# A change to a kernel

A Trainium2 kernel in Tile. Each change is traced through the code before it is run; then its result is given, and at the end why.

## The inputs

From the reference program:

~~~python
kernel_name = 'mk_conv_seq_d2_conv_nchw96_679cf8'
~~~

The reference program's inputs, by name, type and shape:

~~~text
x: float32 [32, 96, 56, 56]
L0_conv_conv_w: float32 [96, 1, 7, 7]
L0_conv_conv_b: float32 [96]
L0_conv_ln_g: float32 [96]
L0_conv_ln_b: float32 [96]
L0_conv_w1: float32 [96, 384]
L0_conv_b1: float32 [384]
L0_conv_w2: float32 [384, 96]
L0_conv_b2: float32 [96]
L0_conv_layer_scale: float32 [96, 1, 1]
L1_conv_conv_w: float32 [96, 1, 5, 5]
L1_conv_conv_b: float32 [96]
L1_conv_x_proj_w: float32 [14, 96]
L1_conv_dt_w: float32 [96, 6]
L1_conv_dt_b: float32 [96]
L1_conv_A_logs: float32 [96, 4]
L1_conv_Ds: float32 [96]
~~~

## The kernel

This version passes the check below.

~~~python
from contextlib import ExitStack
import concourse.bass as bass
import concourse.tile as tile
from concourse import mybir
from concourse._compat import with_exitstack
from concourse.masks import make_identity
F32 = mybir.dt.float32
AF = mybir.ActivationFunctionType
ALU = mybir.AluOpType
PSUM = bass.MemoryType.PSUM
DRAM = bass.MemoryType.DRAM
B, C, H, W = 32, 96, 56, 56
B2, BI = 2, 16
ROWS = B2 * H
COLS = BI * W
HALF = COLS // 2
L = H * W
F = 4 * C
N, R = 4, 6
K1, K2 = 7, 5
WP = 128
W2 = W // 2
MP = 64
P1, P2 = (K1 + 1) // 2, (K2 + 1) // 2
CH = 784
NI = 4
NCH = L // CH
BK = CH // 2
LN_EPS = 1e-5
EPS = 1e-9
RB = 4
CB = 32
DG = C // 3
NG = 3
@with_exitstack
def convnext_then_scan_kernel(
    ctx: ExitStack,
    tc: tile.TileContext,
    x: bass.AP,
    c1w: bass.AP,
    c1b: bass.AP,
    ln_g: bass.AP,
    ln_b: bass.AP,
    w1: bass.AP,
    b1: bass.AP,
    w2: bass.AP,
    b2: bass.AP,
    ls: bass.AP,
    c2w: bass.AP,
    c2b: bass.AP,
    xp: bass.AP,
    xpT: bass.AP,
    dtwT: bass.AP,
    dtb: bass.AP,
    alog: bass.AP,
    ds: bass.AP,
    out: bass.AP,
):
    nc = tc.nc
    const = ctx.enter_context(tc.tile_pool(name="const", bufs=1))
    dram = ctx.enter_context(tc.tile_pool(name="dram", bufs=1, space=DRAM))
    conv1_d = dram.tile([C, ROWS, COLS], F32, name="conv1_d")
    block_d = dram.tile([C, ROWS, COLS], F32, name="block_d")
    conv2_d = dram.tile([C, H, B * W], F32, name="conv2_d")
    du_d = dram.tile([B * NCH, C, 2 * CH], F32, name="du_d")
    rstd_d = dram.tile([ROWS, COLS], F32, name="rstd_d")
    taps1_d = dram.tile([C, 3 * WP * P1], F32, name="taps1_d")
    taps2_d = dram.tile([C, 3 * WP * P2], F32, name="taps2_d")
    def column(src, n, name):
        t = const.tile([n, 1], F32, name=name)
        nc.sync.dma_start(t, src.rearrange("(p o) -> p o", o=1))
        return t
    def across(src, parts, n, name):
        t = const.tile([parts, n], F32, name=name)
        nc.sync.dma_start(t, src.rearrange("(o n) -> o n", o=1).to_broadcast([parts, n]))
        return t
    ident = const.tile([128, 128], F32, name="ident")
    make_identity(nc, ident)
    eps_t = const.tile([128, 1], F32, name="eps_t")
    nc.gpsimd.memset(eps_t, LN_EPS)
    lift_t = const.tile([128, 2], F32, name="lift_t")
    nc.gpsimd.memset(lift_t[:, 0:1], -EPS)
    nc.gpsimd.memset(lift_t[:, 1:2], EPS)
    c1b_t = across(c1b, ROWS, C, "c1b_t")
    c2b_t = across(c2b, 128, C, "c2b_t")
    g_t = column(ln_g, C, "g_t")
    lnb_t = column(ln_b, C, "lnb_t")
    b2_t = column(b2, C, "b2_t")
    ls_t = column(ls, C, "ls_t")
    ls_b = across(ls, 128, C, "ls_b")
    dtb_t = column(dtb, C, "dtb_t")
    ds_t = column(ds, C, "ds_t")
    w1_t = const.tile([C, F], F32, name="w1_t")
    nc.sync.dma_start(w1_t, w1)
    b1_t = const.tile([128, 3], F32, name="b1_t")
    nc.sync.dma_start(b1_t, b1.rearrange("(f p) -> p f", p=128))
    w2_t = const.tile([128, 3, C], F32, name="w2_t")
    nc.sync.dma_start(w2_t, w2.rearrange("(f p) c -> p f c", p=128))
    xp_t = const.tile([R, C], F32, name="xp_t")
    nc.sync.dma_start(xp_t, xp[:R, :])
    xpT_t = const.tile([C, R + 2 * N], F32, name="xpT_t")
    nc.sync.dma_start(xpT_t, xpT)
    dtwT_t = const.tile([R, C], F32, name="dtwT_t")
    nc.sync.dma_start(dtwT_t, dtwT)
    a_t = const.tile([128, NG], F32, name="a_t")
    for g in range(NG):
        nc.sync.dma_start(
            a_t[:, g : g + 1],
            bass.AP(alog.tensor, alog.offset + g * DG, [[1, DG], [C, N], [1, 1]]),
        )
    w1r_t = const.tile([128, C // CB, F], F32, name="w1r_t")
    b1p_t = const.tile([128, 3], F32, name="b1p_t")
    b2r_t = const.tile([128, C // CB], F32, name="b2r_t")
    wd_t = const.tile([C, C], F32, name="wd_t")
    bcw_t = const.tile([C, 32], F32, name="bcw_t")
    pick_t = const.tile([128, 128], F32, name="pick_t")
    sel_t = const.tile([128, DG], F32, name="sel_t")
    dsm_t = const.tile([C, C], F32, name="dsm_t")
    with tc.tile_pool(name="prep", bufs=1) as prep, tc.tile_pool(
        name="prep_ps", bufs=1, space=PSUM
    ) as prep_ps:
        for taps_d, cw, k, flip in ((taps1_d, c1w, K1, False), (taps2_d, c2w, K2, True)):
            kt = prep.tile([C, k, k], F32, name=f"kt{k}")
            nc.sync.dma_start(kt, cw.rearrange("c (i j) -> c i j", j=k))
            pad = prep.tile([C, 3, WP, (k + 1) // 2], F32, name=f"pad{k}")
            nc.vector.memset(pad, 0.0)
            at = H - 1 - k // 2
            for i in range(3):
                for t in range((k + 1) // 2):
                    j = 2 * t + 1 - i
                    if j not in range(k):
                        continue
                    if flip:
                        for r in range(k):
                            nc.vector.tensor_copy(
                                pad[:, i, at + r, t : t + 1], kt[:, k - 1 - r, j : j + 1]
                            )
                    else:
                        nc.vector.tensor_copy(pad[:, i, at : at + k, t], kt[:, :, j])
            nc.sync.dma_start(taps_d, pad.rearrange("c d p t -> c (d p t)"))
        cen = prep.tile([C, C], F32, name="cen")
        nc.vector.tensor_scalar(cen, ident[:C, :C], -1.0 / C, None, ALU.add)
        w1g = prep.tile([C, F], F32, name="w1g")
        nc.vector.tensor_scalar(w1g, w1_t, g_t, None, ALU.mult)
        ps = prep_ps.tile([C, 512], F32, name="ps_w1")
        nc.tensor.matmul(ps[:, :F], lhsT=cen, rhs=w1g, start=True, stop=True)
        for i in range(RB):
            for d in range(C // CB):
                nc.vector.tensor_copy(
                    w1r_t[CB * i : CB * i + CB, d, :], ps[CB * d : CB * d + CB, :F]
                )
        ps = prep_ps.tile([128, 512], F32, name="ps_b1")
        for f in range(3):
            nc.tensor.matmul(
                ps[:, f : f + 1], lhsT=w1_t[:, f * 128 : (f + 1) * 128], rhs=lnb_t,
                start=True, stop=True,
            )
        nc.vector.tensor_add(b1p_t, ps[:, :3], b1_t)
        for f in range(3):
            nc.vector.tensor_mul(w2_t[:, f, :], w2_t[:, f, :], ls_b)
        b2p_t = prep.tile([C, 1], F32, name="b2p_t")
        nc.vector.tensor_mul(b2p_t, b2_t, ls_t)
        for i in range(RB):
            for d in range(C // CB):
                nc.vector.tensor_copy(
                    b2r_t[CB * i : CB * i + CB, d : d + 1], b2p_t[CB * d : CB * d + CB]
                )
        ps = prep_ps.tile([C, 512], F32, name="ps_wd")
        nc.tensor.matmul(ps[:, :C], lhsT=xp_t, rhs=dtwT_t, start=True, stop=True)
        nc.vector.tensor_copy(wd_t, ps[:, :C])
        nc.vector.memset(bcw_t, 0.0)
        nc.vector.tensor_copy(bcw_t[:, : 2 * N], xpT_t[:, R:])
        nc.vector.memset(pick_t, 0.0)
        for k in range(4):
            rows = slice(32 * k, 32 * k + 2 * N)
            at = 32 * k + (k // 2) * N
            nc.vector.tensor_copy(
                pick_t[rows].rearrange("p (d n) -> p d n", n=N),
                ident[rows, at : at + N].rearrange("p (o n) -> p o n", o=1).to_broadcast(
                    [2 * N, DG, N]
                ),
            )
        nc.vector.tensor_reduce(
            sel_t, ident.rearrange("p (d n) -> p d n", n=N), mybir.AxisListType.X, ALU.add
        )
        nc.vector.tensor_scalar(dsm_t, ident[:C, :C], ds_t, None, ALU.mult)
        nc.scalar.activation(a_t, a_t, AF.Exp)
        nc.vector.tensor_scalar(a_t, a_t, -1.0, None, ALU.mult)
    def toeplitz(taps_d, wt, k, c, m):
        n = (k + 1) // 2
        for s in range(2):
            taps = bass.AP(
                taps_d.tensor, taps_d.offset + (c * 3 + 1 - s) * WP * n,
                [[n, H], [WP * n, 2], [1, m * n]],
            )
            nc.sync.dma_start(wt[MP * s : MP * s + H], taps)
        return wt.rearrange("p o m -> p (o m)").rearrange("p (q t) -> p t q", t=n)
    KR = MP + H
    PQ = HALF
    def two(t):
        return t.rearrange("p (s q) -> p s q", s=2)
    with tc.tile_pool(name="c1", bufs=3) as pool, tc.tile_pool(
        name="c1k", bufs=1
    ) as keep, tc.tile_pool(name="c1_ps", bufs=4, space=PSUM) as psum:
        wts = [keep.tile([128, 2, H * P1], F32, name=f"wt1_{i}") for i in range(3)]
        xqs = [keep.tile([128, B2, BI, W2 + 3], F32, name=f"xq_{i}") for i in range(3)]
        for t in wts + xqs:
            nc.vector.memset(t, 0.0)
        first = keep.tile([ROWS, COLS], F32, name="first")
        acc1 = keep.tile([ROWS, COLS], F32, name="acc1")
        acc2 = keep.tile([ROWS, COLS], F32, name="acc2")
        nc.vector.memset(acc1, 0.0)
        nc.vector.memset(acc2, 0.0)
        def by_row(d, s):
            return d[:, s * PQ : (s + 1) * PQ].rearrange("(j m) q -> m j q", j=B2)
        for c in range(C):
            wv = toeplitz(taps1_d, wts[c % 3], K1, c, H)
            xt = pool.tile([128, COLS], F32, name=f"xt1_{c}", tag="xt")
            for j in range(B2):
                nc.sync.dma_start(xt[MP * j : MP * j + H], x[c, j * H : (j + 1) * H])
            xq = xqs[c % 3]
            for j in range(B2):
                xv = xt[MP * j : MP * j + H].rearrange("p (i r s) -> p s i r", i=BI, s=2)
                if j:
                    nc.vector.tensor_copy(xq[:H, j, :, 2 : W2 + 2], xv[:, 1])
                    nc.scalar.copy(xq[MP:KR, j, :, 1 : W2 + 1], xv[:, 0])
                else:
                    nc.gpsimd.tensor_copy(xq[:H, j, :, 2 : W2 + 2], xv[:, 1])
                    nc.scalar.copy(xq[MP:KR, j, :, 1 : W2 + 1], xv[:, 0])
            ps = psum.tile([ROWS, B2, 512], F32, name=f"ps1_{c}", tag="ps")
            for t in range(P1):
                for j in range(B2):
                    nc.tensor.matmul(
                        ps[:, j, :PQ].rearrange("p (i r) -> p i r", i=BI),
                        lhsT=wv[:KR, t],
                        rhs=xq[:KR, j, :, t : t + W2],
                        start=(t == 0),
                        stop=(t == P1 - 1),
                    )
            ht = first if c == 0 else pool.tile([ROWS, COLS], F32, name=f"ht_{c}", tag="ht")
            nc.scalar.activation(
                two(ht), ps[:, :, :PQ], AF.Identity, bias=c1b_t[:, c : c + 1], scale=1.0
            )
            for s in range(2):
                nc.gpsimd.dma_start(by_row(conv1_d[c], s), two(ht)[s * H : (s + 1) * H])
            if c:
                dt = pool.tile([ROWS, COLS], F32, name=f"dt_{c}", tag="dt")
                nc.vector.tensor_sub(dt, ht, first)
                nc.vector.tensor_add(acc1, acc1, dt)
                nc.scalar.activation(dt, dt, AF.Square)
                nc.vector.tensor_add(acc2, acc2, dt)
        sq = keep.tile([ROWS, COLS], F32, name="sq")
        nc.vector.tensor_mul(sq, acc1, acc1)
        nc.vector.scalar_tensor_tensor(
            acc2, in0=sq, scalar=-1.0 / C, in1=acc2, op0=ALU.mult, op1=ALU.add
        )
        nc.vector.tensor_scalar(acc2, acc2, 1.0 / C, 0.0, ALU.mult, ALU.max)
        nc.scalar.activation(acc2, acc2, AF.Sqrt, bias=eps_t[:ROWS], scale=1.0)
        nc.vector.reciprocal(acc1, acc2)
        for s in range(2):
            nc.sync.dma_start(by_row(rstd_d, s), two(acc1)[s * H : (s + 1) * H])
    with tc.tile_pool(name="mlp", bufs=2) as pool, tc.tile_pool(
        name="mlp_h", bufs=3, space=PSUM
    ) as ps_h, tc.tile_pool(name="mlp_o", bufs=2, space=PSUM) as ps_o:
        pin = tc.keep_in_program_order
        blocks = C // CB
        rts: dict = {}
        hts: dict = {}
        xts: dict = {}
        gts: dict = {}
        ots: dict = {}
        def rows_of(d, row, b):
            return d[CB * b : CB * b + CB, row : row + RB, :].rearrange("c r q -> r c q")
        def load_rows(n):
            row = n * RB
            j, m = divmod(row, H)
            rt = pool.tile([128, COLS], F32, name=f"r_{n}", tag="r", bufs=3)
            rts[n] = rt
            nc.sync.dma_start(
                rt, bass.AP(rstd_d.tensor, rstd_d.offset + row * COLS, [[COLS, RB], [0, CB], [1, COLS]])
            )
            for d in range(blocks):
                ht = pool.tile([128, COLS], F32, name=f"h_{n}_{d}", tag="h", bufs=9)
                nc.sync.dma_start(ht, rows_of(conv1_d, row, d))
                hts[n, d] = ht
                xt = pool.tile([128, COLS], F32, name=f"x_{n}_{d}", tag="x", bufs=9)
                for i in range(RB):
                    nc.sync.dma_start(
                        xt[CB * i : CB * i + CB],
                        x[CB * d : CB * d + CB, j * H + H - 1 - m - i, :],
                    )
                xts[n, d] = xt
        def normalise(n, d):
            pin(nc.vector.tensor_mul(hts[n, d], hts[n, d], rts[n]))
        def hidden(n, s, f):
            phs = [
                ps_h.tile([128, 2, 512], F32, name=f"ph_{n}_{s}_{f}_{a}", tag="ph")
                for a in range(RB // 2)
            ]
            for d in range(blocks):
                for i in range(RB):
                    rows = slice(CB * i, CB * i + CB)
                    pin(nc.tensor.matmul(
                        phs[i // 2][:, i % 2, :HALF],
                        lhsT=w1r_t[rows, d, f * 128 : (f + 1) * 128],
                        rhs=hts[n, d][rows, s * HALF : (s + 1) * HALF],
                        start=(d == 0),
                        stop=(d == blocks - 1),
                        tile_position=(CB * i, 0),
                    ))
            for a, ph in enumerate(phs):
                gt = pool.tile([128, 2, HALF], F32, name=f"g_{n}_{s}_{f}_{a}", tag="g", bufs=15)
                nc.scalar.activation(
                    gt, ph[:, :, :HALF], AF.Gelu, bias=b1p_t[:, f : f + 1], scale=1.0
                )
                gts[n, s, f, a] = gt
        def result(n, s, d):
            po = ps_o.tile([128, 512], F32, name=f"po_{n}_{s}_{d}", tag="po")
            for f in range(3):
                for i in range(RB):
                    pin(nc.tensor.matmul(
                        po[CB * i : CB * i + CB, :HALF],
                        lhsT=w2_t[:, f, CB * d : CB * d + CB],
                        rhs=gts[n, s, f, i // 2][:, i % 2],
                        start=(f == 0),
                        stop=(f == 2),
                        tile_position=(0, CB * i),
                    ))
            if s == 0:
                ots[n, d] = pool.tile([128, COLS], F32, name=f"o_{n}_{d}", tag="o", bufs=5)
            ot = ots[n, d]
            pairs = "p (i r) -> p i r"
            pin(nc.vector.scalar_tensor_tensor(
                two(ot)[:, s].rearrange(pairs, i=BI),
                in0=po[:, :HALF].rearrange(pairs, i=BI),
                scalar=b2r_t[:, d : d + 1],
                in1=xts[n, d].rearrange("p (i r s) -> p s i r", i=BI, s=2)[:, s],
                op0=ALU.add,
                op1=ALU.add,
            ))
            if s == 1:
                nc.gpsimd.dma_start(rows_of(block_d, n * RB, d), ot)
        groups = ROWS // RB
        parts = groups * 2
        load_rows(0)
        load_rows(1)
        for d in range(blocks):
            normalise(0, d)
        for k in range(parts + 1):
            n = k // 2
            if k % 2 == 0 and n + 2 < groups:
                load_rows(n + 2)
            for f in range(3):
                if k < parts:
                    hidden(n, k % 2, f)
                if k:
                    result((k - 1) // 2, (k - 1) % 2, f)
                if k % 2 and n + 1 < groups:
                    normalise(n + 1, f)
    with tc.tile_pool(name="c2", bufs=3) as pool, tc.tile_pool(
        name="c2k", bufs=1
    ) as keep, tc.tile_pool(name="c2_ps", bufs=4, space=PSUM) as psum:
        wts = [keep.tile([128, 2, MP * P2], F32, name=f"wt2_{i}") for i in range(3)]
        xps = [keep.tile([128, B2, PQ], F32, name=f"xp2_{i}") for i in range(3)]
        for t in wts + xps:
            nc.vector.memset(t, 0.0)
        for c in range(C):
            wv = toeplitz(taps2_d, wts[c % 3], K2, c, MP)
            xt = xps[c % 3]
            for s in range(2):
                nc.sync.dma_start(xt[MP * s : MP * s + H], by_row(block_d[c], s))
            ps = psum.tile([128, B2, 512], F32, name=f"ps2_{c}", tag="ps")
            for i, t in enumerate((1, 0, 2)):
                lo, hi = max(0, 1 - t), W2 - max(0, t - 1)
                for j in range(B2):
                    nc.tensor.matmul(
                        ps[:, j, :PQ].rearrange("p (i r) -> p i r", i=BI)[:, :, lo:hi],
                        lhsT=wv[:KR, t],
                        rhs=xt[:KR, j].rearrange("p (i r) -> p i r", i=BI)[
                            :, :, lo + t - 1 : hi + t - 1
                        ],
                        start=(i == 0),
                        stop=(i == 2),
                    )
            st = pool.tile([H, B2, BI, W2, 2], F32, name=f"st_{c}", tag="st")
            for s in range(2):
                rows = slice(MP * s, MP * s + H)
                nc.scalar.activation(
                    st.rearrange("p j i r s -> p s j i r")[:, s],
                    ps[rows, :, :PQ].rearrange("p j (i r) -> p j i r", i=BI),
                    AF.Silu, bias=c2b_t[rows, c : c + 1], scale=1.0,
                )
            nc.gpsimd.dma_start(conv2_d[c], st.rearrange("p j i r s -> p (j i r s)"))
    with tc.tile_pool(name="sc", bufs=2) as pool, tc.tile_pool(
        name="sc_k", bufs=1, space=PSUM
    ) as ps_k, tc.tile_pool(name="sc_ps", bufs=2, space=PSUM) as ps_bc, tc.tile_pool(
        name="sc_y", bufs=1, space=PSUM
    ) as ps_y:
        pin = tc.keep_in_program_order
        pv = ps_k.tile([128, 1024], F32, name="pv")
        nc.vector.memset(pv, 0.0)
        zero = pv[:, 1023:1024].to_broadcast([128, CH])
        run = pv[:, :CH]
        steps = B * NCH
        units = steps * NG
        xts: dict = {}
        dus: dict = {}
        bns: dict = {}
        bts: dict = {}
        cts: dict = {}
        reps: dict = {}
        ready: dict = {}
        done: dict = {}
        pys: dict = {}
        pzs: dict = {}
        pks: dict = {}
        carry_p = pool.tile([128, NI * NG], F32, name="carry_p", bufs=1)
        carry_h = pool.tile([128, NI * NG], F32, name="carry_h", bufs=1)
        def place(k):
            p, i = divmod(k, NI)
            return p // NCH * NI + i, p % NCH
        def load(p):
            b, q = place(p * NI)
            hq = H // NCH
            xt = pool.tile([C, hq, NI * W], F32, name=f"xs_{p}", tag="xs", bufs=3)
            pin(nc.sync.dma_start(
                xt,
                conv2_d[:, q * hq : (q + 1) * hq, b * W : (b + NI) * W],
            ))
            xts[p] = xt
        def tokens(k, s):
            p, i = divmod(k, NI)
            hh = H // NCH // 2
            rows = slice(s * hh, (s + 1) * hh) if s is not None else slice(None)
            return xts[p][:, rows, i * W : (i + 1) * W]
        def half(ps, s):
            return ps[:, s, :BK].rearrange("p (h w) -> p h w", w=W)
        def product(ps, wt, k, start=True, stop=True):
            for s in range(2):
                pin(nc.tensor.matmul(
                    half(ps, s), lhsT=wt, rhs=tokens(k, s), start=start, stop=stop
                ))
        def delta_in(k):
            pzs[k] = ps_bc.tile([128, 2, 512], F32, name=f"pz_{k}", tag="bc")
            product(pzs[k][:C], wd_t, k)
        def delta(k):
            du = pool.tile([C, 2, CH], F32, name=f"du_{k}", tag="du", bufs=5)
            o, z = two(du[:, 0, :]), pzs.pop(k)[:C, :, :BK]
            pin(nc.scalar.activation(o, z, AF.Softplus, bias=dtb_t, scale=1.0))
            dus[k] = du
        def rows_bc(k):
            pn = ps_bc.tile([128, 2, 512], F32, name=f"pn_{k}", tag="bc")
            for i in range(4):
                pin(nc.tensor.matmul(
                    half(pn[32 * i : 32 * i + 32], 0), lhsT=bcw_t, rhs=tokens(k, i % 2),
                    start=True, stop=True, tile_position=(0, 32 * i),
                ))
            bn = pool.tile([128, BK], F32, name=f"bn_{k}", tag="bn", bufs=5)
            pin(nc.scalar.copy(bn, pn[:, 0, :BK]))
            bns[k] = bn
        def delta_x(k):
            d, u = (dus[k][:, i, :].rearrange("p (h w) -> p h w", w=W) for i in range(2))
            pin(nc.gpsimd.tensor_mul(u, d, tokens(k, None)))
            pin(nc.sync.dma_start(du_d[k], dus.pop(k).rearrange("p i t -> p (i t)")))
        def spread_bc_in(k):
            bn = bns.pop(k)
            pk = [ps_bc.tile([128, 2, 512], F32, name=f"pk_{k}_{i}", tag="bc") for i in range(2)]
            for i in range(4):
                rows = slice(32 * i, 32 * i + 2 * N)
                pin(nc.tensor.matmul(
                    pk[i // 2][:, i % 2, :BK], lhsT=pick_t[rows], rhs=bn[rows],
                    start=True, stop=True, tile_position=(32 * i, 0),
                ))
            pks[k] = pk
        def spread_bc(k):
            pk = pks.pop(k)
            bt = pool.tile([128, CH], F32, name=f"bt_{k}", tag="bt", bufs=2)
            ct = pool.tile([128, CH], F32, name=f"ct_{k}", tag="ct", bufs=3)
            pin(nc.scalar.copy(two(bt), pk[0][:, :, :BK]))
            pin(nc.scalar.copy(two(ct), pk[1][:, :, :BK]))
            bts[k], cts[k] = bt, ct
        def spread_du(i):
            k, g = divmod(i, NG)
            rep = pool.tile([128, 2, CH], F32, name=f"rep_{i}", tag="rep", bufs=4)
            du = du_d[k, g * DG : (g + 1) * DG, :]
            src = bass.AP(du.tensor, du.offset, [du.ap[0], [0, N], *du.ap[1:]])
            pin(nc.sync.dma_start(rep.rearrange("p i t -> p (i t)"), src))
            reps[i] = rep
        def decay(i):
            da = pool.tile([128, CH], F32, name=f"da_{i}", tag="da", bufs=5)
            g = i % NG
            pin(nc.scalar.activation(da, reps[i][:, 0, :], AF.Exp, scale=a_t[:, g : g + 1]))
            ready[i] = da
        def clamp(i):
            da = ready[i]
            pin(nc.scalar.activation(da, da, AF.Relu, bias=lift_t[:, 0:1], scale=1.0))
            pin(nc.scalar.activation(da, da, AF.Identity, bias=lift_t[:, 1:2], scale=1.0))
        def drive(i):
            ut = pool.tile([128, CH], F32, name=f"u_{i}", tag="u", bufs=5)
            pin(nc.gpsimd.tensor_mul(ut, reps.pop(i)[:, 1, :], bts[i // NG]))
            ready[i] = ready[i], ut
        def scan(i):
            k, g = divmod(i, NG)
            (b, q), col = place(k), k % NI * NG + g
            da, ut = ready.pop(i)
            pin(nc.vector.tensor_tensor_scan(
                run, da, zero, carry_p[:, col : col + 1] if q else 1.0 / EPS, ALU.mult, ALU.add
            ))
            if q < NCH - 1:
                pin(nc.vector.tensor_copy(carry_p[:, col : col + 1], run[:, CH - 1 : CH]))
            pin(nc.vector.scalar_tensor_tensor(
                run, in0=run, scalar=1.0, in1=ut, op0=ALU.min, op1=ALU.mult
            ))
            ht = pool.tile([128, CH], F32, name=f"hs_{i}", tag="hs", bufs=3)
            pin(nc.vector.tensor_tensor_scan(
                ht, da, run, carry_h[:, col : col + 1] if q else 0.0, ALU.mult, ALU.add
            ))
            done[i] = ht
        def weigh(i):
            k, g = divmod(i, NG)
            q, col = place(k)[1], k % NI * NG + g
            hc = pool.tile([128, CH], F32, name=f"hc_{i}", tag="hc", bufs=3)
            ht = done.pop(i)
            pin(nc.gpsimd.tensor_mul(hc, ht, cts[k]))
            if q < NCH - 1:
                pin(nc.gpsimd.tensor_copy(carry_h[:, col : col + 1], ht[:, CH - 1 : CH]))
            done[i] = hc
        def gather(i):
            k, g = divmod(i, NG)
            if g == 0:
                pys[k] = ps_y.tile([C, 2, 512], F32, name=f"py_{k}", tag="py")
                product(pys[k], dsm_t, k, stop=False)
            hc = done.pop(i)
            for s in range(2):
                pin(nc.tensor.matmul(
                    pys[k][g * DG : (g + 1) * DG, s, :BK], lhsT=sel_t,
                    rhs=hc[:, s * BK : (s + 1) * BK], start=False, stop=True,
                    tile_position=(0, g * DG),
                ))
        def store(k):
            b, q = place(k)
            yt = pool.tile([C, CH], F32, name=f"y_{k}", tag="y")
            pin(nc.scalar.copy(two(yt), pys.pop(k)[:, :, :BK]))
            pin(nc.sync.dma_start(out[b, :, q * CH : (q + 1) * CH], yt))
        def at_step(i, fn):
            if i % NG == 0 and 0 <= i // NG < steps:
                fn(i // NG)
        def at_unit(i, fn):
            if 0 <= i < units:
                fn(i)
        PER = NI * NG
        PC = steps // NI
        for i in range(-10, units + 3):
            p, at = divmod(i + 10, PER)
            first = p * NI
            if at == 9 and p + 2 < PC:
                load(p + 2)
            at_unit(i + 6, spread_du)
            if i >= 2:
                at_step(i - 4, store)
            at_unit(i - 1, weigh)
            if p < PC and at == 0:
                if p == 0:
                    load(0)
                    load(1)
            at_step(i + 4, spread_bc)
            if p < PC and at == 0:
                delta_in(first)
                delta_in(first + 1)
            at_unit(i + 3, decay)
            if p < PC and at == 1:
                delta(first)
                delta(first + 1)
                delta_in(first + 2)
                delta_in(first + 3)
            at_unit(i + 3, clamp)
            if p < PC and at == 1:
                delta(first + 2)
                delta(first + 3)
            if p < PC and 1 <= at <= NI:
                delta_x(first + at - 1)
            if p < PC and 2 <= at <= 3:
                rows_bc(first + 2 * at - 4)
                rows_bc(first + 2 * at - 3)
            at_step(i + 5, spread_bc_in)
            at_unit(i + 3, drive)
            at_unit(i, scan)
            at_unit(i - 1, gather)
def kernel(**inputs):
    import numpy as np
    import concourse.bacc as bacc
    from concourse.bass_utils import run_bass_kernel_spmd
    v = {k: np.asarray(a) for k, a in inputs.items()}
    laid = {
        "x": v["x"].reshape(B2, BI, C, H, W).transpose(2, 0, 3, 1, 4).reshape(C, ROWS, COLS),
        "c1w": v["L0_conv_conv_w"].reshape(C, K1 * K1),
        "c1b": v["L0_conv_conv_b"],
        "ln_g": v["L0_conv_ln_g"],
        "ln_b": v["L0_conv_ln_b"],
        "w1": v["L0_conv_w1"],
        "b1": v["L0_conv_b1"],
        "w2": v["L0_conv_w2"],
        "b2": v["L0_conv_b2"],
        "ls": v["L0_conv_layer_scale"].reshape(C),
        "c2w": v["L1_conv_conv_w"].reshape(C, K2 * K2),
        "c2b": v["L1_conv_conv_b"],
        "xp": v["L1_conv_x_proj_w"],
        "xpT": v["L1_conv_x_proj_w"].T,
        "dtwT": v["L1_conv_dt_w"].T,
        "dtb": v["L1_conv_dt_b"],
        "alog": v["L1_conv_A_logs"].T.reshape(N * C),
        "ds": v["L1_conv_Ds"],
    }
    nc = bacc.Bacc("TRN2", target_bir_lowering=False, num_devices=1)
    arrays, args = {}, []
    for name, a in laid.items():
        a = np.ascontiguousarray(a)
        arrays[f"in_{name}_dram"] = a
        args.append(
            nc.dram_tensor(
                f"in_{name}_dram", a.shape, mybir.dt.from_np(a.dtype), kind="ExternalInput"
            ).ap()
        )
    args.append(nc.dram_tensor("out_0_dram", (B, C, L), F32, kind="ExternalOutput").ap())
    with tile.TileContext(nc) as tc:
        convnext_then_scan_kernel(tc, *args)
    r = run_bass_kernel_spmd(nc, [arrays], core_ids=[0])
    return r.results[0]["out_0_dram"].reshape(B, C, H, W)
~~~

## The check

Each version is built for the chip and then run in the instruction-level simulator with its race detector on. The run must end, and the outputs must be finite and agree with the reference within bounds. A version can fail by a data race, a semaphore race, a deadlock, NaN or inf, wrong values, a read of memory that it has not written, or a refusal by the build. The simulator fills memory that was never written with NaN and refuses most reads of bytes that still belong to an earlier tile. Tile gives a tile its slot at its first write; tiles of one tag take their slots in the order in which the code first writes them, while other ready work may be reordered; a deadlock over slots is found when the kernel is built.

## Change 1, to the kernel above

~~~diff
--- before.py
+++ after.py
@@ -22,10 +22,11 @@
 W2 = W // 2
 MP = 64
 P1, P2 = (K1 + 1) // 2, (K2 + 1) // 2
-CH = 784
-NI = 4
+CH = 1568
+NI = 2
 NCH = L // CH
-BK = CH // 2
+HT = CH // 2
+BK = HT // 2
 LN_EPS = 1e-5
 EPS = 1e-9
 RB = 4
@@ -62,7 +63,7 @@
     conv1_d = dram.tile([C, ROWS, COLS], F32, name="conv1_d")
     block_d = dram.tile([C, ROWS, COLS], F32, name="block_d")
     conv2_d = dram.tile([C, H, B * W], F32, name="conv2_d")
-    du_d = dram.tile([B * NCH, C, 2 * CH], F32, name="du_d")
+    du_d = dram.tile([B * NCH, C, 2, CH], F32, name="du_d")
     rstd_d = dram.tile([ROWS, COLS], F32, name="rstd_d")
     taps1_d = dram.tile([C, 3 * WP * P1], F32, name="taps1_d")
     taps2_d = dram.tile([C, 3 * WP * P2], F32, name="taps2_d")
@@ -393,13 +394,11 @@
             nc.gpsimd.dma_start(conv2_d[c], st.rearrange("p j i r s -> p (j i r s)"))
     with tc.tile_pool(name="sc", bufs=2) as pool, tc.tile_pool(
         name="sc_k", bufs=1, space=PSUM
-    ) as ps_k, tc.tile_pool(name="sc_ps", bufs=2, space=PSUM) as ps_bc, tc.tile_pool(
-        name="sc_y", bufs=1, space=PSUM
-    ) as ps_y:
+    ) as ps_k, tc.tile_pool(name="sc_ps", bufs=2, space=PSUM) as psum:
         pin = tc.keep_in_program_order
-        pv = ps_k.tile([128, 1024], F32, name="pv")
+        pv = ps_k.tile([128, 2048], F32, name="pv")
         nc.vector.memset(pv, 0.0)
-        zero = pv[:, 1023:1024].to_broadcast([128, CH])
+        zero = pv[:, 2047:2048].to_broadcast([128, CH])
         run = pv[:, :CH]
         steps = B * NCH
         units = steps * NG
@@ -409,100 +408,90 @@
         bts: dict = {}
         cts: dict = {}
         reps: dict = {}
-        ready: dict = {}
-        done: dict = {}
-        pys: dict = {}
+        hss: dict = {}
         pzs: dict = {}
-        pks: dict = {}
         carry_p = pool.tile([128, NI * NG], F32, name="carry_p", bufs=1)
         carry_h = pool.tile([128, NI * NG], F32, name="carry_h", bufs=1)
+        HQ = H // NCH
         def place(k):
             p, i = divmod(k, NI)
             return p // NCH * NI + i, p % NCH
+        def bank_pair(name):
+            return psum.tile([128, 2, 512], F32, name=name, tag="bc")
         def load(p):
             b, q = place(p * NI)
-            hq = H // NCH
-            xt = pool.tile([C, hq, NI * W], F32, name=f"xs_{p}", tag="xs", bufs=3)
+            xt = pool.tile([C, HQ, NI * W], F32, name=f"xs_{p}", tag="xs", bufs=3)
             pin(nc.sync.dma_start(
-                xt,
-                conv2_d[:, q * hq : (q + 1) * hq, b * W : (b + NI) * W],
+                xt, conv2_d[:, q * HQ : (q + 1) * HQ, b * W : (b + NI) * W]
             ))
             xts[p] = xt
-        def tokens(k, s):
+        def tokens(k, s, n):
             p, i = divmod(k, NI)
-            hh = H // NCH // 2
-            rows = slice(s * hh, (s + 1) * hh) if s is not None else slice(None)
-            return xts[p][:, rows, i * W : (i + 1) * W]
+            hh = HQ // n
+            return xts[p][:, s * hh : (s + 1) * hh, i * W : (i + 1) * W]
         def half(ps, s):
             return ps[:, s, :BK].rearrange("p (h w) -> p h w", w=W)
-        def product(ps, wt, k, start=True, stop=True):
+        def delta_in(k, h):
+            pzs[k, h] = bank_pair(f"pz_{k}_{h}")
             for s in range(2):
                 pin(nc.tensor.matmul(
-                    half(ps, s), lhsT=wt, rhs=tokens(k, s), start=start, stop=stop
+                    half(pzs[k, h][:C], s), lhsT=wd_t, rhs=tokens(k, 2 * h + s, 4),
+                    start=True, stop=True,
                 ))
-        def delta_in(k):
-            pzs[k] = ps_bc.tile([128, 2, 512], F32, name=f"pz_{k}", tag="bc")
-            product(pzs[k][:C], wd_t, k)
-        def delta(k):
-            du = pool.tile([C, 2, CH], F32, name=f"du_{k}", tag="du", bufs=5)
-            o, z = two(du[:, 0, :]), pzs.pop(k)[:C, :, :BK]
+        def delta(k, h):
+            du = pool.tile([C, 2, HT], F32, name=f"du_{k}_{h}", tag="du", bufs=4)
+            o, z = two(du[:, 0, :]), pzs.pop((k, h))[:C, :, :BK]
             pin(nc.scalar.activation(o, z, AF.Softplus, bias=dtb_t, scale=1.0))
-            dus[k] = du
+            dus[k, h] = du
+        def delta_x(k, h):
+            du = dus.pop((k, h))
+            d, u = (du[:, i, :].rearrange("p (h w) -> p h w", w=W) for i in range(2))
+            pin(nc.gpsimd.tensor_mul(u, d, tokens(k, h, 2)))
+            pin(nc.sync.dma_start(du_d[k][:, :, h * HT : (h + 1) * HT], du))
         def rows_bc(k):
-            pn = ps_bc.tile([128, 2, 512], F32, name=f"pn_{k}", tag="bc")
-            for i in range(4):
+            pn = bank_pair(f"pn_{k}")
+            for h in range(2):
+                for i in range(4):
+                    pin(nc.tensor.matmul(
+                        half(pn[32 * i : 32 * i + 32], h), lhsT=bcw_t,
+                        rhs=tokens(k, 2 * h + i % 2, 4),
+                        start=True, stop=True, tile_position=(0, 32 * i),
+                    ))
+            bn = pool.tile([128, 2, BK], F32, name=f"bn_{k}", tag="bn")
+            pin(nc.scalar.copy(bn, pn[:, :, :BK]))
+            bns[k] = bn
+        def spread(k, kind, h):
+            to, name = ((bts, "bt"), (cts, "ct"))[kind]
+            if h == 0:
+                to[k] = pool.tile([128, CH], F32, name=f"{name}_{k}", tag=name)
+            pk = bank_pair(f"pk_{k}_{kind}_{h}")
+            for s in range(2):
+                at = 32 * (2 * kind + s)
+                rows = slice(at, at + 2 * N)
                 pin(nc.tensor.matmul(
-                    half(pn[32 * i : 32 * i + 32], 0), lhsT=bcw_t, rhs=tokens(k, i % 2),
-                    start=True, stop=True, tile_position=(0, 32 * i),
+                    pk[:, s, :BK], lhsT=pick_t[rows], rhs=bns[k][rows, h],
+                    start=True, stop=True, tile_position=(at, 0),
                 ))
-            bn = pool.tile([128, BK], F32, name=f"bn_{k}", tag="bn", bufs=5)
-            pin(nc.scalar.copy(bn, pn[:, 0, :BK]))
-            bns[k] = bn
-        def delta_x(k):
-            d, u = (dus[k][:, i, :].rearrange("p (h w) -> p h w", w=W) for i in range(2))
-            pin(nc.gpsimd.tensor_mul(u, d, tokens(k, None)))
-            pin(nc.sync.dma_start(du_d[k], dus.pop(k).rearrange("p i t -> p (i t)")))
-        def spread_bc_in(k):
-            bn = bns.pop(k)
-            pk = [ps_bc.tile([128, 2, 512], F32, name=f"pk_{k}_{i}", tag="bc") for i in range(2)]
-            for i in range(4):
-                rows = slice(32 * i, 32 * i + 2 * N)
-                pin(nc.tensor.matmul(
-                    pk[i // 2][:, i % 2, :BK], lhsT=pick_t[rows], rhs=bn[rows],
-                    start=True, stop=True, tile_position=(32 * i, 0),
-                ))
-            pks[k] = pk
-        def spread_bc(k):
-            pk = pks.pop(k)
-            bt = pool.tile([128, CH], F32, name=f"bt_{k}", tag="bt", bufs=2)
-            ct = pool.tile([128, CH], F32, name=f"ct_{k}", tag="ct", bufs=3)
-            pin(nc.scalar.copy(two(bt), pk[0][:, :, :BK]))
-            pin(nc.scalar.copy(two(ct), pk[1][:, :, :BK]))
-            bts[k], cts[k] = bt, ct
+            pin(nc.scalar.copy(two(to[k][:, h * HT : (h + 1) * HT]), pk[:, :, :BK]))
         def spread_du(i):
             k, g = divmod(i, NG)
             rep = pool.tile([128, 2, CH], F32, name=f"rep_{i}", tag="rep", bufs=4)
-            du = du_d[k, g * DG : (g + 1) * DG, :]
-            src = bass.AP(du.tensor, du.offset, [du.ap[0], [0, N], *du.ap[1:]])
+            du = du_d[k, g * DG : (g + 1) * DG, :, :]
+            src = bass.AP(du.tensor, du.offset, [du.ap[0], [0, N], [1, 2 * CH]])
             pin(nc.sync.dma_start(rep.rearrange("p i t -> p (i t)"), src))
             reps[i] = rep
         def decay(i):
-            da = pool.tile([128, CH], F32, name=f"da_{i}", tag="da", bufs=5)
-            g = i % NG
-            pin(nc.scalar.activation(da, reps[i][:, 0, :], AF.Exp, scale=a_t[:, g : g + 1]))
-            ready[i] = da
-        def clamp(i):
-            da = ready[i]
+            g, da = i % NG, reps[i][:, 0, :]
+            pin(nc.scalar.activation(da, da, AF.Exp, scale=a_t[:, g : g + 1]))
             pin(nc.scalar.activation(da, da, AF.Relu, bias=lift_t[:, 0:1], scale=1.0))
             pin(nc.scalar.activation(da, da, AF.Identity, bias=lift_t[:, 1:2], scale=1.0))
         def drive(i):
-            ut = pool.tile([128, CH], F32, name=f"u_{i}", tag="u", bufs=5)
-            pin(nc.gpsimd.tensor_mul(ut, reps.pop(i)[:, 1, :], bts[i // NG]))
-            ready[i] = ready[i], ut
+            ut = reps[i][:, 1, :]
+            pin(nc.gpsimd.tensor_mul(ut, ut, bts[i // NG]))
         def scan(i):
             k, g = divmod(i, NG)
-            (b, q), col = place(k), k % NI * NG + g
-            da, ut = ready.pop(i)
+            q, col = place(k)[1], k % NI * NG + g
+            da, ut = (reps[i][:, j, :] for j in range(2))
             pin(nc.vector.tensor_tensor_scan(
                 run, da, zero, carry_p[:, col : col + 1] if q else 1.0 / EPS, ALU.mult, ALU.add
             ))
@@ -511,81 +500,74 @@
             pin(nc.vector.scalar_tensor_tensor(
                 run, in0=run, scalar=1.0, in1=ut, op0=ALU.min, op1=ALU.mult
             ))
-            ht = pool.tile([128, CH], F32, name=f"hs_{i}", tag="hs", bufs=3)
+            ht = pool.tile([128, CH], F32, name=f"hs_{i}", tag="hs", bufs=5)
             pin(nc.vector.tensor_tensor_scan(
                 ht, da, run, carry_h[:, col : col + 1] if q else 0.0, ALU.mult, ALU.add
             ))
-            done[i] = ht
+            hss[i] = ht
         def weigh(i):
             k, g = divmod(i, NG)
             q, col = place(k)[1], k % NI * NG + g
-            hc = pool.tile([128, CH], F32, name=f"hc_{i}", tag="hc", bufs=3)
-            ht = done.pop(i)
-            pin(nc.gpsimd.tensor_mul(hc, ht, cts[k]))
+            ht = hss[i]
             if q < NCH - 1:
                 pin(nc.gpsimd.tensor_copy(carry_h[:, col : col + 1], ht[:, CH - 1 : CH]))
-            done[i] = hc
-        def gather(i):
-            k, g = divmod(i, NG)
-            if g == 0:
-                pys[k] = ps_y.tile([C, 2, 512], F32, name=f"py_{k}", tag="py")
-                product(pys[k], dsm_t, k, stop=False)
-            hc = done.pop(i)
+            pin(nc.gpsimd.tensor_mul(ht, ht, cts[k]))
+        def gather(k, h):
+            py = bank_pair(f"py_{k}_{h}")
             for s in range(2):
                 pin(nc.tensor.matmul(
-                    pys[k][g * DG : (g + 1) * DG, s, :BK], lhsT=sel_t,
-                    rhs=hc[:, s * BK : (s + 1) * BK], start=False, stop=True,
-                    tile_position=(0, g * DG),
+                    half(py[:C], s), lhsT=dsm_t, rhs=tokens(k, 2 * h + s, 4),
+                    start=True, stop=False,
                 ))
-        def store(k):
+            for s in range(2):
+                cols = slice((2 * h + s) * BK, (2 * h + s + 1) * BK)
+                for g in range(NG):
+                    pin(nc.tensor.matmul(
+                        py[g * DG : (g + 1) * DG, s, :BK], lhsT=sel_t,
+                        rhs=hss[k * NG + g][:, cols], start=False, stop=True,
+                        tile_position=(0, g * DG),
+                    ))
             b, q = place(k)
-            yt = pool.tile([C, CH], F32, name=f"y_{k}", tag="y")
-            pin(nc.scalar.copy(two(yt), pys.pop(k)[:, :, :BK]))
-            pin(nc.sync.dma_start(out[b, :, q * CH : (q + 1) * CH], yt))
-        def at_step(i, fn):
-            if i % NG == 0 and 0 <= i // NG < steps:
-                fn(i // NG)
+            yt = pool.tile([C, HT], F32, name=f"y_{k}_{h}", tag="y")
+            pin(nc.scalar.copy(two(yt), py[:C, :, :BK]))
+            pin(nc.sync.dma_start(out[b, :, q * CH + h * HT : q * CH + (h + 1) * HT], yt))
         def at_unit(i, fn):
             if 0 <= i < units:
                 fn(i)
         PER = NI * NG
         PC = steps // NI
-        for i in range(-10, units + 3):
-            p, at = divmod(i + 10, PER)
-            first = p * NI
-            if at == 9 and p + 2 < PC:
-                load(p + 2)
-            at_unit(i + 6, spread_du)
-            if i >= 2:
-                at_step(i - 4, store)
-            at_unit(i - 1, weigh)
-            if p < PC and at == 0:
+        halves = [(i, h) for i in range(NI) for h in range(2)]
+        for i in range(-11, units + 2):
+            p, at = divmod(i + 8, PER)
+            g = i % NG
+            if at == 0:
                 if p == 0:
                     load(0)
-                    load(1)
-            at_step(i + 4, spread_bc)
-            if p < PC and at == 0:
-                delta_in(first)
-                delta_in(first + 1)
-            at_unit(i + 3, decay)
-            if p < PC and at == 1:
-                delta(first)
-                delta(first + 1)
-                delta_in(first + 2)
-                delta_in(first + 3)
-            at_unit(i + 3, clamp)
-            if p < PC and at == 1:
-                delta(first + 2)
-                delta(first + 3)
-            if p < PC and 1 <= at <= NI:
-                delta_x(first + at - 1)
-            if p < PC and 2 <= at <= 3:
-                rows_bc(first + 2 * at - 4)
-                rows_bc(first + 2 * at - 3)
-            at_step(i + 5, spread_bc_in)
-            at_unit(i + 3, drive)
+                if p + 1 < PC:
+                    load(p + 1)
+            at_unit(i + 3, spread_du)
+            at_unit(i - 1, weigh)
+            at_unit(i + 2, decay)
+            at_unit(i + 1, drive)
+            if g == 1 and 0 <= (i + 2) // NG < steps:
+                for h in range(2):
+                    spread((i + 2) // NG, 0, h)
+            if g == 2 and 0 <= (i + 1) // NG < steps:
+                for h in range(2):
+                    spread((i + 1) // NG, 1, h)
+            if g == 2 and 0 <= (i + 4) // NG < steps:
+                rows_bc((i + 4) // NG)
+            if 0 <= p < PC and at == 0:
+                for j, h in halves:
+                    delta_in(p * NI + j, h)
+                    delta(p * NI + j, h)
+            if 0 <= p < PC and at < 4:
+                j, h = halves[at]
+                delta_x(p * NI + j, h)
             at_unit(i, scan)
-            at_unit(i - 1, gather)
+            if g == 0 and 0 <= i // NG - 1 < steps:
+                for h in range(2):
+                    gather(i // NG - 1, h)
 def kernel(**inputs):
     import numpy as np
     import concourse.bacc as bacc
~~~

### Trace

1. Hunks in diff order.
   - Constants: `CH` 1568, `NI` 2, so `NCH` 2; `HT` 784, `BK` still 392.
   - `du_d` becomes `[B * NCH, C, 2, CH]`.
   - Pools: `sc_y` is dropped, and `pv` grows to 2048 words with `zero` at column 2047. Tag `bc` (bufs 2) now carries pz, pn, pk and py.
   - `tokens` takes a divisor. `delta_in`, `delta` and `delta_x` work on halves; tag `du` has bufs 4.
   - `rows_bc` and `spread` change the layout of `bn`, `bt` and `ct`.
   - `decay` and `drive` work in place in `rep`. `weigh` works in place in `hs` (bufs 5).
   - `gather` takes in the store, by halves.
   - The main loop has new offsets, and `load(p + 1)` sits at `at == 0`; tag `xs` keeps bufs 3.

2. PSUM space. `pv` is 2048 × 4 = 8 KiB per partition, four banks. `bc` is 2 slots × 2 banks, four more. That makes eight, which fits exactly. `run` spans columns 0..1567, so `zero` at 2047 is never overwritten after the memset. Each scan and the min/multiply has one tensor input from PSUM, which is within the Trainium skill's PSUM limit of one for VectorE.

3. SBUF space, per partition: xs 3 × 12544 = 37632; du 4 × 6272 = 25088; bn 2 × 3136 = 6272; bt and ct 4 × 6272 = 25088; rep 4 × 12544 = 50176; hs 5 × 6272 = 31360; y 2 × 3136 = 6272. The sum is 181888. The constants add roughly 11 KiB. The total is well below about 208 KiB.

4. Are the token indices consistent? `HQ` = 28. `tokens(k, 2 * h + s, 4)` takes 7 rows, 7 × 56 = 392 = `BK`. `tokens(k, h, 2)` takes 14 rows = 784 = `HT`. In `rows_bc`, quadrant i holds quarter 2h + i % 2. `spread` with kind 1 reads rows 64 + 32s, meaning i = 2 + s and again quarter 2h + s. Its output goes to `h * HT` plus s × 392. The indices agree.

5. Are two row tiles put in one bank? `spread` writes row tile `at` to `pk[:, s]`, and the two values of s are different banks. `rows_bc` uses column tiles in different quadrants of a bank. In `gather` the dsm product starts both banks, then quadrants 0..2 accumulate with `start=False`. This closes.

6. Does `spread_du` read `du_d` before it is written? For group p, `delta_x` runs at i = 6p−8 to 6p−5. The first `spread_du(6p)` is at i = 6p−3. All four halves are written earlier, and the source AP `[1, 2 * CH]` covers a contiguous row of 3136. This closes.

7. Are the in-place values right? `decay(u)` is at i = u−2, `drive(u)` at u−1, `scan(u)` at u. `weigh(u)` at u+1 copies the last column to `carry_h` before it multiplies. `bt` for step k is written at 3k−2 and first used at 3k−1; `ct` is written at 3k−1 and first used at 3k+1. Values are sound.

8. Slots of rep and hs. `rep(u+4)` is first written at i = u+1, after `scan(u)` in code order. `hs(3k+5)` needs `hs(3k)`, read last by `gather(k)` at i = 3k+3. Both releases come earlier in the code. The four du tiles of one group come after all four earlier `delta_x` calls. These close.

9. Slots of xs. First trips: i = −8 gives p = 0, at = 0, so `load(0)` and `load(1)`. i = −2 gives p = 1 and `load(2)`. All three slots are held. i = 4 gives p = 2 and `load(3)`, which needs the slot of `xts[0]`. Who reads `xts[0]` last? Steps 0 and 1 belong to group 0. `gather(1, h)` reads it through `rhs=tokens(k, 2 * h + s, 4)`. It is called when `i // NG - 1` is 1 and g is 0, at i = 6. So the load at i = 4 waits for matmuls written two iterations later. For comparison, the old loop put `load(p + 2)` at i = 12p−1, after the gather at 12p−2 that starts the last step of group p−1. The new placement lost that order.

10. Is a late release alone fatal? Only if reaching `gather(1)` needs something queued behind `load(3)` on sync. Both the load and `spread_du` are pinned on `nc.sync`. At i = 4 the code runs `load(p + 1)` first, then `at_unit(i + 3, spread_du)`, which is unit 7. Rep 7 therefore arrives only after `load(3)` has issued.
   - At i = 5, `decay(7)` is pinned on ScalarE and reads rep 7. ScalarE stops there.
   - Also at i = 5, after it, `spread(2, 1, h)` takes `pk_2_1_0` and `pk_2_1_1`, and `rows_bc(3)` takes `pn_3`. Each is emptied by a pinned `nc.scalar.copy`, all behind `decay(7)`.
   - Tag `bc` has two slots. `pn_3` needs the slot of `pk_2_1_0`, whose copy is blocked. `py_1_0` and `py_1_1` come after it on TensorE and need further copies.

11. Could `gather(1)` overtake those allocations? All matmuls concerned are wrapped in `pin`, and tiles of one tag are first written in code order, so no. Could the earlier scalar work free enough? The pairs allocated up to i = 4 are emptied before `decay(7)`, which gives two free slots; `pk_2_1_0` and `pk_2_1_1` use both. `pn_3` and both halves of `py_1` still lack slots.

12. The cycle closes: `load(3)` waits for the dsm matmuls of `gather(1)`; these wait for `bc` slots; those wait for scalar copies behind `decay(7)`; it waits for `spread_du(7)`, which is pinned behind `load(3)` on sync. The pattern recurs at p = 3 up to p = 30, but p = 2 meets it first. At p = 31 `load` is skipped.

13. Weighing: layout, values, PSUM placement and SBUF space all trace clean. The xs lifetime against the `bc` slots forms a cycle through fixed orders only, independent of timing. The forecast is a deadlock over slots, found when the kernel is built, before any value is computed.

Verdict before the run: it deadlocks (chance of passing: 4 in 100).

### Result

The version deadlocked.

~~~text
DeadlockException: Deadlock detected!
Tile xs_3_10838 (needed by I-10839, InstDMACopy from kernel.py::424) is waiting for a slot of tag 'xs' of pool 'sc' (bufs=3); all of that tag's slots are held by xs_0_10620, xs_1_10622, xs_2_10665.
Tile pn_3_10901 (needed by I-10902, InstMatmult from kernel.py::455) is waiting for a slot of tag 'bc' of pool 'sc_ps' (bufs=2); all of that tag's slots are held by pk_2_1_0_10893, pk_2_1_1_10897.
If the tiles on a line above must be live at the same time, raise bufs= for their tag or give some of them another tag.
  line 607, in kernel: with tile.TileContext(nc) as tc:
~~~

## Trying a fix

Steps 9 to 12 found this. `xs_3` is `load(3)`, stuck while `xs_0`, `xs_1` and `xs_2` hold bufs=3; `pn_3` is `rows_bc(3)`, stuck behind `pk_2_1_0` and `pk_2_1_1` in tag `bc` (bufs=2). Loading after `gather(1)` at i = 6 breaks the cycle.

~~~diff
--- before.py
+++ after.py
@@ -541,9 +541,9 @@
             p, at = divmod(i + 8, PER)
             g = i % NG
-            if at == 0:
-                if p == 0:
-                    load(0)
-                if p + 1 < PC:
-                    load(p + 1)
+            if at == 0 and p == 0:
+                load(0)
+                load(1)
+            if at == 3 and 0 < p < PC - 1:
+                load(p + 1)
             at_unit(i + 3, spread_du)
             at_unit(i - 1, weigh)
~~~

`load(p + 1)` now comes at i = 6p−5, one iteration after `gather(2p−3)` ends the use of `xts[p − 2]`, and three before `delta_in` needs the new tile. The first two loads stay together, and each group loads once. The slots of `bc`, `bn`, `bt`, `ct`, `rep`, `du` and `hs` are likewise released earlier in code order. No space is added. The remaining risk is a value or simulator fault that the deadlock hid. Chance of passing: 90 in 100.

The patched version passed the check.

The run confirms that the order is cured; on a chip the patched version was not run. Each load from `load(2)` on is issued three trips later, which shortens its lead over `delta_in` to three trips, and nothing else of the change is given up. By the code, a fourth `xs` slot would also do: it adds 12544 bytes to 181888, with room left for the constants, but no run tested it.

## Why change 1 failed

The rule, from the settled Tile behaviour: a tile takes its slot at its first write, and the release of that slot must not need any work queued behind the write. A fixed order on one queue counts as such a need, and so does a slot of another tag.

Before the change, `load(p + 2)` stood at i = 12p-1, one trip after the last reader of the `xs` tile that it replaces, at 12p-2.

On a chip. The build stops while the instructions are being ordered, so no program exists and nothing reaches a chip.

The trace in hindsight. The forecast was right. Step 9 decided it by dating the load against the last reader of `xts[0]`, and steps 10 to 12 closed the cycle through `decay(7)` and the two `bc` slots. The SBUF sum of 181888 in step 3 and the recurrence up to p = 30 in step 12 recount correctly. The patched version keeps the layouts of steps 2 to 8, so its pass bears out in the simulator what those steps found about space, indices and in-place reuse.

To carry over. When a change moves a pinned prefetch in a software-pipelined loop, date its first write against the last reader of the tile whose slot it takes. If that reader is written later, check whether its path needs anything pinned behind the prefetch, including slots of other tags.
